# Causal attention and mixture-of-experts layer with shared expert, eight batches

A Trainium2 kernel in raw Bass, and a series of changes to it. Each change is traced through the code, then its result is given.

The kernel runs a causal attention block and then a routed mixture-of-experts block with a shared expert for eight batches. Python lists of timed tasks, cut into a prologue, a two-batch body that is looped three times and an epilogue, give SP, PE, ScalarE, GpSimd and VectorE one common order, so the attention of later batches overlaps the experts of earlier ones. Within a segment, semaphore waits computed from task numbers order producers, consumers, PSUM banks and SBUF halves such as those of `coef_b`; a task outside the segment has number 0 and gives no wait. Between segments the four compute engines drain, SP waits for outstanding DMAs, clears the semaphores and releases the engines through `seg_go`. The separate semaphore `last_stored` lets the last output store of a segment run on into the next one.

## The inputs

The reference program's inputs, by name, type and shape:

~~~text
L0_attn_x: float32 [8, 512, 128]
L0_attn_q_proj_weight: float32 [128, 128]
L0_attn_k_proj_weight: float32 [128, 128]
L0_attn_v_proj_weight: float32 [128, 128]
L0_attn_o_proj_weight: float32 [128, 128]
L0_ffn_router_w: float32 [64, 128]
L0_ffn_e_bias: float32 [64]
L0_ffn_Wg: float32 [64, 128, 64]
L0_ffn_Wu: float32 [64, 128, 64]
L0_ffn_Wd: float32 [64, 64, 128]
L0_ffn_SWg: float32 [128, 128]
L0_ffn_SWu: float32 [128, 128]
L0_ffn_SWd: float32 [128, 128]
~~~

## The kernel

This version passes the check below. Parts that the changes do not touch are left out, as marked.

~~~python
import math
from contextlib import ExitStack
import concourse.bass as bass
from concourse import mybir
F32 = mybir.dt.float32
F32R = mybir.dt.float32r
BF16 = mybir.dt.bfloat16
ALU = mybir.AluOpType
ACT = mybir.ActivationFunctionType
AX_X = mybir.AxisListType.X
P = 128
B, S, D = 8, 512, 128
NH, C = 16, 8
NT = S // P
E, I = 64, 64
PAIRS = E * I // P
SHARED = 0
UNITS = PAIRS + 1
NG = 8
GE = E // NG
TK_STEPS = 20
CONSTS = 5
TOPG, TOPK = 4, 8
ROUTE_SCALE = 2.5
EPS = 1e-5
HG = 4
GROUPS = NH // HG
SPLIT_BY_DVE = 3
CHUNKS = 5
PARTS = 3
QK_ROWS = PARTS * PARTS * C
STACK = 96
VW = C + 1
VPAD = NH * VW + 32 - VW
BIG = 3.0e38
FOUND = 1.0e38
HEAD_COLS = 1280
KB_AT = (0, 512, 1024, 896)
ST_PARTS = ((0,), (1, 3), (2,))
MX_PARTS = ((0, 1), (2,), (3,))
def attention_places(max_at, st_at, pace, proj_at, stack_at, tail_at, tk_pace):
    out = [(proj_at - 3.4, "ld", 0), (proj_at, "q", 0), (proj_at + 1, "k", 0), (proj_at + 2, "v", 0),
           (tail_at - 4, "ldtok", 0)]
    for step in range(2):
        out += [(proj_at + 0.5 + 0.4 * step, "qsplit", step),
                (proj_at + 1.5 + 0.4 * step, "ksplit", step)]
    for g in range(GROUPS):
        last = HG * (g + 1) * pace
        out += [(stack_at[g] + 0.02, "rs", g),
                (max_at + last + 0.42 * pace, "mT", g),
                (st_at + last + 0.1 * pace, "pv", g), (st_at + last + 0.42 * pace, "ot", g),
                (st_at + last + 0.54 * pace, "on", g)]
        for step in range(4):
            out.append((max_at + last + (0.12 * step - 0.12) * pace, "mn", 4 * g + step))
    for h in range(NH):
        for part, off in enumerate((0.05, 0.33, 0.55)):
            out.append((max_at + (h + off) * pace, "mx", 3 * h + part))
        for part, off in enumerate((0.2, 0.45, 0.7)):
            out.append((st_at + (h + off) * pace, "st", 3 * h + part))
        out.append((st_at + (h + 0.72) * pace, "mask", h))
    for after_tail, kind, i in ((0.1, "attT", 0), (1.1, "oproj", 0), (1.4, "ln", 0), (1.6, "ln", 1),
                                (1.8, "ln", 2), (2.15, "x1", 0), (2.8, "x1T", 0), (3.7, "router", 0)):
        out.append((tail_at + after_tail, kind, i))
    for step in range(TK_STEPS):
        out.append((tail_at + 4.1 + tk_pace * step, "tk", step))
    out.append((tail_at + 4.3 + tk_pace * TK_STEPS, "coefT", 0))
    out += [(max(-0.7, out[-1][0] + 0.1), "c", 0), (max(0.3, out[-1][0] + 0.2), "c", 1)]
    return out
STEADY = attention_places(-54, -43, 2, -60, (-57, -56.8, -51.9, -43.9), -10, 0.23)
PACKED = {0: attention_places(5, 12, 1, 0, (2.1, 2.2, 2.3, 2.4), 29, 0.15),
          1: attention_places(23, 31, 1, 14, (19, 23, 24.1, 28.1), 60, 0.15)}
BEYOND = 4.5
def moe_places():
    out = []
    for u in range(UNITS):
        out += [(u, "g", u), (u + 0.25, "u", u), (u + 0.3, "a", u), (u + 0.55, "b", u),
                (u + 2.2, "d", u)]
        if u != SHARED:
            out.append((u + 0.6, "h", u))
    for j in range(2, PAIRS // 2):
        out.append((2 * j - 1.35, "c", j))
    out += [(UNITS + 1.25, "fin", 0), (UNITS + 1.7, "finT", 0), (UNITS + 1.8, "ln", 3),
            (UNITS + 2.1, "ln", 4), (UNITS + 2.4, "ln", 5), (UNITS + 2.8, "finx", 0)]
    return out
def order(first_step, last_step, batches):
    out = []
    for n in batches:
        for at, kind, i in STEADY:
            if first_step <= math.floor(n + max((at - BEYOND) / UNITS, -2)) <= last_step:
                out.append((n * UNITS + at, kind, n, i))
        if first_step <= n <= last_step:
            out += [(n * UNITS + at, kind, n, i) for at, kind, i in moe_places()]
    return [(kind, n, i) for _, kind, n, i in sorted(out, key=lambda x: x[0])]
def prologue_order():
    here = set(order(-2, -1, range(B)))
    out = [(at, kind, n, i) for n in PACKED for at, kind, i in PACKED[n] if (kind, n, i) in here]
    assert len(out) == len(here)
    out += [(at, "wld", 0, j) for j, at in enumerate((-3, -2.9, 2.0, 2.41, 2.42))]
    out += [(at, "chunk", 0, j) for j, at in enumerate((2.21, 2.22, 2.23, 4, 5))]
    return [(kind, n, i) for _, kind, n, i in sorted(out, key=lambda x: x[0])]
BANK_SM = ("q", "k", "v", "mx", "mT")
BANK_O = ("pv", "ot", "attT", "oproj", "x1T", "router", "coefT", "finT")
LN = ("oproj", "finT")
class Segment:
    def __init__(self, tasks):
        self.tasks = tasks
        self.numbers = {}
        for kinds in (BANK_SM, BANK_O, LN, ("q", "k")) + tuple((k,) for k in {t[0] for t in tasks}):
            here = [t for t in tasks if t[0] in kinds]
            self.numbers[kinds] = {t: n + 1 for n, t in enumerate(here)}
    def nth(self, kinds, task):
        return self.numbers.get(kinds, {}).get(task, 0)
    def total(self, kinds):
        return len(self.numbers.get(kinds, {}))
def build(nc, x, xT, wqT, wkT, wvT, woT, rwT, bias, Wg, Wu, Wd, SWgu, SWd, ident, causal, out):
    x_tok = x.rearrange("(b t p) d -> b p t d", t=NT, p=P)
    out_tok = out.rearrange("(b t p) d -> b p t d", t=NT, p=P)
    q_rows_dram = nc.dram_tensor("q_rows_dram", [PARTS, PARTS, C, NH, S], BF16).ap()
    k_rows_dram = nc.dram_tensor("k_rows_dram", [PARTS, PARTS, C, NH, S], BF16).ap()
    coef_dram = nc.dram_tensor("coef_dram", [2, E, S], F32).ap()
    PRO = Segment(prologue_order())
    BODY = Segment(order(0, 1, range(B)))
    EPI = Segment(order(6, 7, range(B)))
    BODY_RUNS = (B - 2) // 2
    with ExitStack() as ctx:
        def sb(name, shape, dt=F32):
            return ctx.enter_context(nc.sbuf_tensor(name, shape, dt))
        def bank(name):
            return ctx.enter_context(nc.psum_tensor(name, [P, 512], F32))
        sems = []
        def sem(name):
            s = ctx.enter_context(nc.semaphore(name))
            sems.append(s)
            return s
        wg_hi, wg_lo = sb("wg_hi", [P, E * I], F32R), sb("wg_lo", [P, E * I], F32R)
        wu_hi, wu_lo = sb("wu_hi", [P, E * I], F32R), sb("wu_lo", [P, E * I], F32R)
        wd_sb = sb("wd_sb", [P, PAIRS * D])
        sgu_hi, sgu_lo = sb("sgu_hi", [P, 2 * P], F32R), sb("sgu_lo", [P, 2 * P], F32R)
        sd_sb = sb("sd_sb", [P, D])
# ... lines 140 to 188 left out
        ffn_T = sb("ffn_T", [P, S])
        out_sb = sb("out_sb", [P, NT, D])
        acc, pg, pu, ob = bank("acc"), bank("pg"), bank("pu"), bank("ob")
        sm_bank = bank("sm0"), bank("sm1")
# ... lines 193 to 202 left out
        maxrows_in = [sem(f"maxrows_in{g}") for g in range(GROUPS)]
        st_full, exp_done = sem("st_full"), sem("exp_done")
        probs_ready = sem("probs_ready")
        var_done, rstd_done, x1_done = sem("var_done"), sem("rstd_done"), sem("x1_done")
        x1hi_done, coef_done = sem("x1hi_done"), sem("coef_done")
        coef_stored = sem("coef_stored")
        c_in = [sem(f"c_in{j}") for j in range(2)]
        g_full, u_full, d_full = sem("g_full"), sem("u_full"), sem("d_full")
        tanh_done, a_done, b_done = sem("tanh_done"), sem("a_done"), sem("b_done")
        h_done = sem("h_done")
        acc_free = sem("acc_free")
        out_ready, out_stored = sem("out_ready"), sem("out_stored")
        dve_step = sem("dve_step")
        wqkv_in = sem("wqkv_in")
        w_in = sem("w_in")
        id_in = sem("id_in")
        split_in = [sem(f"split_in{j}") for j in range(CHUNKS)]
        hi_done = sem("hi_done")
        lo_done = sem("lo_done")
        waiting_free = sem("waiting_free")
        zero_done = sem("zero_done")
        const_done = sem("const_done")
        seg_done = ctx.enter_context(nc.semaphore("seg_done"))
        seg_go = ctx.enter_context(nc.semaphore("seg_go"))
        last_stored = ctx.enter_context(nc.semaphore("last_stored"))
        seg_ack = ctx.enter_context(nc.semaphore("seg_ack"))
        wide = E * I // 2
        waiting = probs[:, :, :].rearrange("p h c -> p (h c)")
        chunks = [(SWgu, sgu_hi[:, :], sgu_lo[:, :], hid[:, 0, 0:2 * P])]
        for cols, place in ((slice(0, wide), waiting), (slice(wide, 2 * wide), wd_sb)):
            chunks += [(Wg[:, cols], wg_hi[:, cols], wg_lo[:, cols], place[:, 0:wide]),
                       (Wu[:, cols], wu_hi[:, cols], wu_lo[:, cols], place[:, wide:2 * wide])]
        assert len(chunks) == CHUNKS
        small = [(wo_sb, woT), (rw_sb, rwT), (bias_sb, bias.unsqueeze(0).to_broadcast([P, E])), (sd_sb, SWd)]
        block = ctx.enter_context(nc.Block())
        def after(eng, seg, s, kinds, task, per=1):
            n = seg.nth(kinds, task)
            if n:
                eng.wait_ge(s, n * per)
        def bank_free(eng, seg, s, kinds, task, banks=1):
            n = seg.nth(kinds, task) - banks
            if n > 0:
                eng.wait_ge(s, n)
        def sm_of(seg, task):
            return sm_bank[seg.nth(BANK_SM, task) % 2]
        def group_nth(seg, kind, n, g):
            return sum(t[0] == kind and t[2] == g and t[1] <= n for t in seg.tasks)
        def end_segment(eng):
            eng.drain().then_inc(seg_done, 1)
            eng.wait_ge(seg_go, 1)
            eng.sem_inc(seg_ack, 1)
        def run(eng, tasks_of, last_too=False):
            tasks_of(PRO, 0)
            end_segment(eng)
            with eng.Fori(0, BODY_RUNS) as i:
                tasks_of(BODY, i * 2)
                end_segment(eng)
            tasks_of(EPI, 0)
        @block.sync
        def _(sp):
            for dst, src in ((wq_sb, wqT), (wk_sb, wkT), (wv_sb, wvT)):
                sp.dma_start(dst[:, :], src).then_inc(wqkv_in, 16)
            def tasks(seg, base):
                for kind, n, i in seg.tasks:
# ... lines 267 to 270 left out
                    if kind == "ld":
                        after(sp, seg, sm_full, BANK_SM, ("v", n - 1, 0))
                        sp.dma_start(xT_sb[:, :], xT[base + n]).then_inc(x_in, 16)
                    if kind == "ldtok":
                        after(sp, seg, ob_free, BANK_O, ("oproj", n - 1, 0))
                        sp.dma_start(xtok_sb[:, :, :], x_tok[base + n]).then_inc(xtok_in, 16)
                    if kind == "q" and seg is PRO and n == 0:
                        sp.dma_start(id_sb[:, :], ident).then_inc(id_in, 16)
                        sp.dma_start(hid[:, 2, :], causal).then_inc(id_in, 16)
                    if kind == "rs" and seg is PRO and (n, i) == (0, 0):
                        for dst, src in small:
                            sp.dma_start(dst[:, :], src).then_inc(w_in, 16)
                    if kind == "mT" and seg is PRO and (n, i) == (0, 1):
                        sp.wait_ge(lo_done, CHUNKS - SPLIT_BY_DVE)
                        sp.dma_start(wd_sb[:, :], Wd).then_inc(w_in, 16)
                    if kind in ("qsplit", "ksplit") and i == 1:
                        kind = kind[0]
                        after(sp, seg, parts_done, ("q", "k"), (kind, n, 0))
                        for g in range(GROUPS):
                            if seg.nth(("rs",), ("rs", n - 1, g)):
                                sp.wait_ge(stacked[g], 16 * 2 * group_nth(seg, "rs", n - 1, g))
                        for p in range(PARTS):
                            dst = q_rows_dram[p] if kind == "q" else k_rows_dram[:, p]
                            sp.dma_start(dst.rearrange("o c h t -> (c h) o t"),
                                         qk_parts[:, kind == "k", p, :].unsqueeze(1).to_broadcast([P, PARTS, S]))\
                                .then_inc(parts_stored, 16)
                    if kind == "rs" and seg is PRO and (n, i) == (0, 0):
                        sp.wait_ge(zero_done, 2)
                        sp.wait_ge(const_done, 1)
                    if kind == "rs":
                        after(sp, seg, parts_stored, ("q", "k"), ("k", n, 0), 16 * PARTS)
                        after(sp, seg, st_full, ("st",), ("st", n - 1, 3 * (HG * i + HG) - 1))
                        hs = slice(HG * i, HG * i + HG)
                        for stack, dram in ((q_stack, q_rows_dram), (k_stack, k_rows_dram)):
                            sp.dma_start(stack[0:QK_ROWS, hs, :], dram[:, :, :, hs].rearrange("a b c h t -> (a b c) h t"))\
                                .then_inc(stacked[i], 16)
                    if kind == "mT":
                        after(sp, seg, sm_free, BANK_SM, (kind, n, i))
                        dst = q_stack[QK_ROWS:QK_ROWS + PARTS, HG * i:HG * i + HG, :]
                        sp.dma_start(dst.rearrange("p h (t q) -> p (h t) q", q=P), max_rows[:, :])\
                            .then_inc(maxrows_in[i], 16)
                    if kind == "coefT":
                        after(sp, seg, ob_free, BANK_O, task)
                        sp.dma_start(coef_dram[par], coef_T[:, par, :]).then_inc(coef_stored, 16)
                    if kind == "c":
                        after(sp, seg, coef_stored, ("coefT",), ("coefT", n, 0), 16)
                        before = ("h", n, 2 * i - 2) if i >= 2 else ("h", n - 1, UNITS - 3 + 2 * i)
                        after(sp, seg, h_done, ("h",), before)
                        src = coef_dram[par, 4 * i:4 * i + 4].rearrange("(e j) t -> e (j t)", e=2)
                        sp.dma_start(coef_b[:, i % 2, :, :].rearrange("p j t -> p (j t)"),
                                     src.unsqueeze(0).to_broadcast([I, 2, 2 * S])).then_inc(c_in[i % 2], 16)
                    if kind == "finx":
                        after(sp, seg, out_ready, ("finx",), (kind, n, i))
                        if seg.nth(("finx",), task) == 1:
                            sp.sem_clear(last_stored)
                        sp.dma_start(out_tok[base + n], out_sb[:, :, :])\
                            .then_inc(last_stored if seg.nth(("finx",), task) == 2 else out_stored, 16)
            def finish(seg, last=False):
                if seg is PRO:
                    sp.wait_ge(w_in, 16 * (len(small) + 1))
                for s, kinds, per in ((x_in, ("ld",), 16), (xtok_in, ("ldtok",), 16),
                                      (parts_stored, ("q", "k"), 16 * PARTS),
                                      (coef_stored, ("coefT",), 16)):
                    if seg.total(kinds):
                        sp.wait_ge(s, seg.total(kinds) * per)
                for g in range(GROUPS):
                    for s, kind, per in ((stacked[g], "rs", 16 * 2), (maxrows_in[g], "mT", 16)):
                        many = sum(t[0] == kind and t[2] == g for t in seg.tasks)
                        if many:
                            sp.wait_ge(s, many * per)
                for half in range(2):
                    many = sum(t[0] == "c" and t[2] % 2 == half for t in seg.tasks)
                    if many:
                        sp.wait_ge(c_in[half], 16 * many)
                if seg.total(("finx",)):
                    sp.wait_ge(out_stored, 16)
                else:
                    sp.sem_inc(last_stored, 16)
                if last:
                    sp.wait_ge(last_stored, 16)
                    return
                sp.wait_ge(seg_done, 4)
                sp.sem_clear(range(sems[0].num, sems[-1].num + 1))
                sp.sem_clear(seg_done)
                sp.sem_inc(seg_go, 1)
                sp.wait_ge(seg_ack, 4)
                sp.sem_clear(seg_go)
                sp.sem_clear(seg_ack)
            tasks(PRO, 0)
            finish(PRO)
            with sp.Fori(0, BODY_RUNS) as i:
                tasks(BODY, i * 2)
                finish(BODY)
            tasks(EPI, 0)
            finish(EPI, last=True)
        @block.tensor
        def _(pe):
            def split_products(psum, hi, lo, par, first=True):
                pe.matmul(psum[:, :], hi, x1_hi[:, par, :], start=True, stop=False)
                pe.matmul(psum[:, :], hi, x1_lo[:, par, :], start=False, stop=False)
                return pe.matmul(psum[:, :], lo, x1_hi[:, par, :], start=False, stop=True)
            def tasks(seg, base):
                for kind, n, i in seg.tasks:
                    task = (kind, n, i)
                    par = n % 2
# ... lines 376 to 378 left out
                    if kind in BANK_O:
                        bank_free(pe, seg, ob_free, BANK_O, task)
                    if kind == "q" and seg is PRO and n == 0:
                        pe.wait_ge(wqkv_in, 16 * 3)
                    if kind == "mx" and seg is PRO and (n, i) == (0, 0):
                        pe.wait_ge(const_done, CONSTS)
                        pe.wait_ge(zero_done, 2)
                        pe.wait_ge(w_in, 16 * len(small))
                    if kind in ("q", "k"):
                        after(pe, seg, x_in, ("ld",), ("ld", n, 0), 16)
                        w = wq_sb if kind == "q" else wk_sb
                        pe.matmul(sm[:, :], w[:, :], xT_sb[:, :], start=True, stop=True).then_inc(sm_full, 1)
                    if kind == "v":
# ... lines 392 to 395 left out
                    if kind == "mx":
                        h, part = divmod(i, 3)
                        if i % (3 * HG) == 0 and seg.nth(("rs",), ("rs", n, h // HG)):
                            pe.wait_ge(stacked[h // HG], 16 * 2 * group_nth(seg, "rs", n, h // HG))
                        col = 0
# ... lines 401 to 411 left out
                    if kind == "st":
                        h, part = divmod(i, 3)
                        if i % (3 * HG) == 0 and seg.nth(("mT",), ("mT", n, h // HG)):
                            pe.wait_ge(maxrows_in[h // HG], 16 * group_nth(seg, "mT", n, h // HG))
                        bank_free(pe, seg, exp_done, ("st",), task, banks=2)
# ... lines 417 to 444 left out
                    if kind == "oproj" or kind == "router":
                        lhs, rhs, wide = (ev, wo_sb, D) if kind == "oproj" else (x1T, rw_sb, E)
                        for t in range(NT):
                            mm = pe.matmul(ob[:, t * wide:(t + 1) * wide], lhs[:, t * P:(t + 1) * P], rhs[:, :],
                                           start=True, stop=True)
                        mm.then_inc(ob_full, 1)
                    if kind == "coefT":
                        after(pe, seg, coef_done, ("coefT",), task)
                        for t in range(NT):
                            mm = pe.transpose(ob[0:E, t * P:(t + 1) * P], chosen[:, t, :], id_sb[:, :])
                        mm.then_inc(ob_full, 1)
                    if kind == "g":
                        bank_free(pe, seg, a_done, ("g",), task)
                        after(pe, seg, ob_free, BANK_O, ("x1T", n, 0))
                        w = slice((i - 1) * P, i * P)
                        hi, lo = (sgu_hi[:, 0:P], sgu_lo[:, 0:P]) if i == SHARED else (wg_hi[:, w], wg_lo[:, w])
                        split_products(pg, hi, lo, par).then_inc(g_full, 1)
                    if kind == "u":
                        bank_free(pe, seg, b_done, ("u",), task)
                        w = slice((i - 1) * P, i * P)
                        hi, lo = (sgu_hi[:, P:2 * P], sgu_lo[:, P:2 * P]) if i == SHARED else (wu_hi[:, w], wu_lo[:, w])
                        split_products(pu, hi, lo, par).then_inc(u_full, 1)
                    if kind == "d":
                        if i == SHARED:
                            after(pe, seg, b_done, ("b",), ("b", n, i))
                            after(pe, seg, acc_free, ("fin",), ("fin", n - 1, 0))
                        else:
                            after(pe, seg, h_done, ("h",), ("h", n, i))
                        w = sd_sb[:, :] if i == SHARED else wd_sb[:, (i - 1) * D:i * D]
                        pe.matmul(acc[:, :], w, hid[:, i % 3, :], start=(i == 0), stop=(i == UNITS - 1))\
                            .then_inc(d_full, 1)
            run(pe, tasks)
        @block.scalar
        def _(act):
            def tasks(seg, base):
                for kind, n, i in seg.tasks:
                    task = (kind, n, i)
                    par = n % 2
# ... lines 483 to 490 left out
                    if kind == "st":
                        h, part = divmod(i, 3)
                        after(act, seg, st_full, ("st",), task)
                        if seg is PRO and (n, i) == (0, 0):
                            act.wait_ge(waiting_free, SPLIT_BY_DVE)
                        if part == 0 and h % HG == 0:
                            before = ("pv", n, h // HG - 1) if h else ("pv", n - 1, GROUPS - 1)
                            after(act, seg, ob_full, BANK_O, before)
# ... lines 499 to 529 left out
        def _(pool):
            pool.memset(k_stack[64:STACK, :, :], 1.0).then_inc(zero_done, 1)
            pool.wait_ge(zero_done, 1)
            pool.memset(v_sb[:, :, :, :], 0.0).then_inc(zero_done, 1)
            def tasks(seg, base):
                for kind, n, i in seg.tasks:
                    task = (kind, n, i)
# ... lines 537 to 551 left out
                    if kind == "h":
# ... lines 553 to 556 left out
                        if many and seg.nth(("c",), ("c", n, half)):
                            pool.wait_ge(c_in[half % 2], 16 * many)
                        pool.tensor_tensor(hid[:, i % 3, :], hid[:, i % 3, :], coef_b[:, half % 2, j, :], ALU.mult)\
                            .then_inc(h_done, 1)
            run(pool, tasks)
        @block.vector
        def _(dve):
            steps = [0]
            last_of = {}
            def done(ins, chain):
                steps[0] += 1
                ins.then_inc(dve_step, 1)
                last_of[chain] = steps[0]
            def ready(chain):
                if chain in last_of:
                    dve.wait_ge(dve_step, last_of[chain])
# ... lines 573 to 579 left out
            def add_residual(seg, task, x_in):
                after(dve, seg, ob_full, BANK_O, task)
                dve.tensor_tensor(y[:, :, :].rearrange("p t d -> p (t d)"), ob[:, :],
                                  x_in.rearrange("p t d -> p (t d)"), ALU.add).then_inc(ob_free, 1)
# ... lines 584 to 597 left out
            def normalise(seg, task, dst, s):
                after(dve, seg, rstd_done, LN, task)
                for t in range(NT):
                    last = dve.tensor_scalar(dst[:, t, :], y[:, t, :], mv[:, t, 0:1], rstd[:, t:t + 1],
                                             ALU.subtract, ALU.mult)
                last.then_inc(s, 1)
            sfc_groups = sfc[:, :].rearrange("p (g e) -> p g e", e=GE)
            def pairs_of(ap, many):
                both = ap[:, 0:many].rearrange("p (g e) -> p g e", e=2)
                return both[:, :, 0], both[:, :, 1]
            def merge(many, hi, lo, hi_out, lo_out):
                m = many // 2
                dve.tensor_tensor(merge_tmp[:, 0:m], *pairs_of(lo, many), ALU.max)
                dve.tensor_tensor(hi_out[:, 0:m], *pairs_of(hi, many), ALU.max)
                return dve.tensor_tensor(lo_out[:, 0:m], *pairs_of(hi, many), ALU.min)
            def merge_rest(many, lo_out):
                m = many // 2
                return dve.tensor_tensor(lo_out[:, 0:m], lo_out[:, 0:m], merge_tmp[:, 0:m], ALU.max)
            def each_tile(f):
                for t in range(NT):
                    last = f(t)
                return last
            def routing_step(i):
# ... lines 621 to 651 left out
                elif i == 13:
                    last = each_tile(lambda t: dve.max(e_top[:, t, :], sfc[:, t * E:(t + 1) * E]))
                elif i == 14:
                    last = each_tile(lambda t: dve.match_replace(chosen[:, t, :], e_top[:, t, :],
# ... lines 656 to 663 left out
                elif i == 18:
                    last = dve.reciprocal(w_sum[:, :], w_sum[:, :])
                else:
                    dve.scalar_tensor_tensor(chosen[:, :, :], chosen[:, :, :], 0.5 * ROUTE_SCALE,
                                             w_sum[:, :].unsqueeze(2).to_broadcast([P, NT, E]),
# ... lines 669 to 671 left out
            def tasks(seg, base):
                steps[0] = 0
                last_of.clear()
                for kind, n, i in seg.tasks:
                    task = (kind, n, i)
                    par = n % 2
                    if kind == "chunk" and i < SPLIT_BY_DVE:
                        _, hi, lo, place = chunks[i]
                        dve.wait_ge(hi_done, i + 1)
# ... lines 681 to 686 left out
                    if kind in ("qsplit", "ksplit"):
                        parts = qk_parts[:, kind == "ksplit"]
                        if i == 0:
                            after(dve, seg, sm_free, BANK_SM, (kind[0], n, 0))
                            done(dve.tensor_copy(parts[:, 1, :], rest[:, :]), kind)
                        else:
                            ready(kind)
                            dve.tensor_tensor(parts[:, 2, :], rest[:, :], parts[:, 1, :], ALU.subtract)\
                                .then_inc(parts_done, 1)
                    if kind == "v" and seg is PRO and n == 0:
                        dve.wait_ge(zero_done, 2)
                        for half in range(2):
                            ones = v_sb[:, half, :, 0:NH * VW].rearrange("p t (h e) -> p t h e", e=VW)[:, :, :, C]
                            last = dve.memset(ones, 1.0)
                        last.then_inc(const_done, 1)
# ... lines 702 to 707 left out
                    if kind == "mx":
# ... lines 709 to 711 left out
                        for qb in MX_PARTS[part]:
                            wide = (qb + 1) * P
                            last = dve.tensor_tensor_reduce(
                                out=max_out[:, seg.nth(BANK_SM, task) % 2, col:col + wide],
                                in0=sm_of(seg, task)[:, col:col + wide], in1=causal_sb[:, S - wide:S],
                                scale=1.0, scalar=-BIG, op0=ALU.add, op1=ALU.max,
                                accum_out=row_max[:, h // HG % 2, h % HG, qb:qb + 1])
                            col += wide
                        last.then_inc(sm_free, 1)
                    if kind == "mn":
# ... lines 722 to 730 left out
                        elif step == 2:
                            ready("mn")
                            done(dve.tensor_copy(max_parts[:, 1, :], max_rest[:, :]), "mn")
                        else:
                            ready("mn")
                            dve.tensor_tensor(max_parts[:, 2, :], max_rest[:, :], max_parts[:, 1, :],
                                              ALU.subtract).then_inc(maxparts_done, 1)
                    if kind == "mT":
                        after(dve, seg, sm_full, BANK_SM, task)
                        before = ("mT", n, i - 1) if i else ("mT", n - 1, GROUPS - 1)
                        if seg.nth(("mT",), before):
                            dve.wait_ge(maxrows_in[before[2]], 16 * group_nth(seg, *before))
                        dve.tensor_copy(max_rows[:, :], sm_of(seg, task)[0:PARTS * HG * NT, 0:P // 2].bitcast(BF16))\
# ... lines 744 to 757 left out
                    if kind == "ln":
                        norm_step(seg, i % 3, ("oproj" if i < 3 else "finT", n, 0))
                    if kind == "x1":
                        normalise(seg, ("oproj", n, 0), x1[:, par], x1_done)
                    if kind == "x1T":
                        after(dve, seg, x1hi_done, ("x1T",), task)
                        dve.tensor_tensor(x1_lo[:, par, :], ob[:, :], x1_hi[:, par, :].bitcast(F32),
                                          ALU.subtract).then_inc(ob_free, 1)
                    if kind == "tk":
                        if i == 0:
                            after(dve, seg, ob_free, BANK_O, ("router", n, 0))
                        else:
                            ready("tk")
                        routing_step(i)
                    if kind == "a":
                        after(dve, seg, tanh_done, ("g",), ("g", n, i))
                        dve.scalar_tensor_tensor(hid[:, i % 3, :], hid[:, i % 3, :], 1.0, pg[:, :],
                                                 ALU.add, ALU.mult).then_inc(a_done, 1)
                    if kind == "b":
                        after(dve, seg, a_done, ("a",), ("a", n, i))
                        after(dve, seg, u_full, ("u",), ("u", n, i))
                        if i == SHARED:
                            ins = dve.scalar_tensor_tensor(hid[:, i % 3, :], hid[:, i % 3, :], 0.5, pu[:, :],
                                                           ALU.mult, ALU.mult)
                        else:
                            ins = dve.tensor_tensor(hid[:, i % 3, :], hid[:, i % 3, :], pu[:, :], ALU.mult)
                        ins.then_inc(b_done, 1)
                    if kind == "finT":
                        add_residual(seg, task, x1[:, par])
                    if kind == "finx":
                        dve.wait_ge(last_stored if seg.nth(("finx",), task) == 1 else out_stored, 16)
                        normalise(seg, ("finT", n, 0), out_sb, out_ready)
            run(dve, tasks)
def kernel(**inputs):
    import numpy as np
    import concourse.bacc as bacc
    from concourse.bass_utils import run_bass_kernel_spmd
    a = {k.removeprefix("L0_attn_").removeprefix("L0_ffn_"): np.asarray(v) for k, v in inputs.items()}
    quads = {k: a[k].reshape(E // 4, 2, 2, *a[k].shape[1:]) for k in ("Wg", "Wu", "Wd")}
    arrays = {
        "x": a["x"].reshape(B * S, D),
        "xT": a["x"].transpose(0, 2, 1),
        **{f"w{n}T": a[f"{n}_proj_weight"].reshape(NH, C, D).transpose(1, 0, 2).reshape(D, D).T for n in "qk"},
         "wvT": a["v_proj_weight"].T,
        "woT": a["o_proj_weight"].T, "rwT": a["router_w"].T, "bias": a["e_bias"],
        "Wg": quads["Wg"].transpose(3, 0, 2, 4, 1).reshape(D, E * I),
        "Wu": quads["Wu"].transpose(3, 0, 2, 4, 1).reshape(D, E * I),
        "Wd": quads["Wd"].transpose(3, 1, 0, 2, 4).reshape(P, PAIRS * D),
        "SWgu": np.concatenate([a["SWg"], a["SWu"]], axis=1), "SWd": a["SWd"],
        "ident": np.eye(P, dtype=np.float32),
        "causal": np.where(np.arange(S)[None, :] > np.arange(P)[:, None] + S - P, -BIG, 0.0).astype(np.float32),
    }
    arrays = {k: np.ascontiguousarray(v) for k, v in arrays.items()}
    nc = bacc.Bacc("TRN2", target_bir_lowering=False, num_devices=1)
    aps = {k: nc.dram_tensor(f"in_{k}", v.shape, mybir.dt.from_np(v.dtype), kind="ExternalInput").ap()
           for k, v in arrays.items()}
    out = nc.dram_tensor("out_0", (B * S, D), F32, kind="ExternalOutput").ap()
    build(nc, out=out, **aps)
    r = run_bass_kernel_spmd(nc, [{f"in_{k}": v for k, v in arrays.items()}], core_ids=[0])
    return r.results[0]["out_0"].reshape(B, S, D)
~~~

## The check

Each version is built for the chip and then run in the instruction-level simulator with its race detector on. The run must end, and the outputs must be finite and agree with the reference within bounds. A version can fail by a data race (a PSUM bank conflict among them), a semaphore race, a deadlock, NaN or inf, wrong values, a read of memory that it has not written, or a refusal by the build. The simulator fills memory that was never written with NaN and refuses most reads of bytes that still belong to an earlier tile.

## Change 1, to the kernel above

~~~diff
--- before.py
+++ after.py
@@ -69,7 +69,7 @@
 STEADY = attention_places(-54, -43, 2, -60, (-57, -56.8, -51.9, -43.9), -10, 0.23)
 PACKED = {0: attention_places(5, 12, 1, 0, (2.1, 2.2, 2.3, 2.4), 29, 0.15),
           1: attention_places(23, 31, 1, 14, (19, 23, 24.1, 28.1), 60, 0.15)}
-BEYOND = 4.5
+BEYOND = 2.5
 def moe_places():
     out = []
     for u in range(UNITS):
@@ -77,8 +77,8 @@
                 (u + 2.2, "d", u)]
         if u != SHARED:
             out.append((u + 0.6, "h", u))
-    for j in range(2, PAIRS // 2):
-        out.append((2 * j - 1.35, "c", j))
+    for j in range(PAIRS // 2):
+        out.append((2 * j - 1.35 if j else -0.7, "c", j))
     out += [(UNITS + 1.25, "fin", 0), (UNITS + 1.7, "finT", 0), (UNITS + 1.8, "ln", 3),
             (UNITS + 2.1, "ln", 4), (UNITS + 2.4, "ln", 5), (UNITS + 2.8, "finx", 0)]
     return out
@@ -86,7 +86,7 @@
     out = []
     for n in batches:
         for at, kind, i in STEADY:
-            if first_step <= math.floor(n + max((at - BEYOND) / UNITS, -2)) <= last_step:
+            if first_step <= math.floor(n + (at - BEYOND) / UNITS) <= last_step:
                 out.append((n * UNITS + at, kind, n, i))
         if first_step <= n <= last_step:
             out += [(n * UNITS + at, kind, n, i) for at, kind, i in moe_places()]
@@ -224,7 +224,6 @@
         const_done = sem("const_done")
         seg_done = ctx.enter_context(nc.semaphore("seg_done"))
         seg_go = ctx.enter_context(nc.semaphore("seg_go"))
-        last_stored = ctx.enter_context(nc.semaphore("last_stored"))
         seg_ack = ctx.enter_context(nc.semaphore("seg_ack"))
         wide = E * I // 2
         waiting = probs[:, :, :].rearrange("p h c -> p (h c)")
@@ -321,16 +320,13 @@
                                      src.unsqueeze(0).to_broadcast([I, 2, 2 * S])).then_inc(c_in[i % 2], 16)
                     if kind == "finx":
                         after(sp, seg, out_ready, ("finx",), (kind, n, i))
-                        if seg.nth(("finx",), task) == 1:
-                            sp.sem_clear(last_stored)
-                        sp.dma_start(out_tok[base + n], out_sb[:, :, :])\
-                            .then_inc(last_stored if seg.nth(("finx",), task) == 2 else out_stored, 16)
+                        sp.dma_start(out_tok[base + n], out_sb[:, :, :]).then_inc(out_stored, 16)
             def finish(seg, last=False):
                 if seg is PRO:
                     sp.wait_ge(w_in, 16 * (len(small) + 1))
                 for s, kinds, per in ((x_in, ("ld",), 16), (xtok_in, ("ldtok",), 16),
                                       (parts_stored, ("q", "k"), 16 * PARTS),
-                                      (coef_stored, ("coefT",), 16)):
+                                      (coef_stored, ("coefT",), 16), (out_stored, ("finx",), 16)):
                     if seg.total(kinds):
                         sp.wait_ge(s, seg.total(kinds) * per)
                 for g in range(GROUPS):
@@ -338,16 +334,7 @@
                         many = sum(t[0] == kind and t[2] == g for t in seg.tasks)
                         if many:
                             sp.wait_ge(s, many * per)
-                for half in range(2):
-                    many = sum(t[0] == "c" and t[2] % 2 == half for t in seg.tasks)
-                    if many:
-                        sp.wait_ge(c_in[half], 16 * many)
-                if seg.total(("finx",)):
-                    sp.wait_ge(out_stored, 16)
-                else:
-                    sp.sem_inc(last_stored, 16)
                 if last:
-                    sp.wait_ge(last_stored, 16)
                     return
                 sp.wait_ge(seg_done, 4)
                 sp.sem_clear(range(sems[0].num, sems[-1].num + 1))
@@ -785,7 +772,7 @@
                     if kind == "finT":
                         add_residual(seg, task, x1[:, par])
                     if kind == "finx":
-                        dve.wait_ge(last_stored if seg.nth(("finx",), task) == 1 else out_stored, 16)
+                        after(dve, seg, out_stored, ("finx",), ("finx", n - 1, 0), 16)
                         normalise(seg, ("finT", n, 0), out_sb, out_ready)
             run(dve, tasks)
 def kernel(**inputs):
~~~

The change sets `BEYOND` to 2.5, drops the clamp in `order`, emits every `c` in `moe_places` while `attention_places` still emits `c` 0 and 1, replaces `last_stored` with `out_stored`, and drops the `c_in` waits from `finish`. Two things are to be checked: whether every `c_in` increment lands before `finish` clears it, and whether any two loads into one half of `coef_b` are ordered.

`attention_places` puts `c` 0 at -0.7 and `c` 1 at 0.3. floor((at - 2.5) / 33) is -1 for both, so batch 0's two loads belong to `PRO`, where `PACKED[0]` places them at 36.4 and 36.5. Each adds 16 to its `c_in`. The pool waits on `c_in` in its `h` task, but `PRO` covers steps -2 and -1 and gets no `h`. `finish(PRO)` waits for `w_in`, `x_in`, `xtok_in`, `parts_stored`, `coef_stored`, `stacked` and `maxrows_in`, then for four engine drains. None of these covers the two loads, so `sp.sem_clear(range(...))` resets `c_in[0]` while its 16 may still be due. An increment landing afterwards would count towards `BODY`'s loads.

`BODY` opens with batch 0's `c` 0 again, whose `before`, `("h", -1, 30)`, has number 0, so nothing orders it after the `PRO` load into that half. `("c", 1, 0)` also stands twice at 32.3, both behind `h` number 30. This second fault lies in `BODY`; the clear that ends `PRO` is met first.

Verdict: it fails with a semaphore race.

Result: the version failed with a semaphore race.

~~~text
SemaphoreRace: SP (I-158) clears semaphore 127:c_in0 from 16 to 0 but is not ordered after these increments of it, which may then land after it:
  SP (I-141) (incremented it to 16)
~~~

## Change 2, to the kernel above

~~~diff
--- before.py
+++ after.py
@@ -77,8 +77,8 @@
                 (u + 2.2, "d", u)]
         if u != SHARED:
             out.append((u + 0.6, "h", u))
-    for j in range(2, PAIRS // 2):
-        out.append((2 * j - 1.35, "c", j))
+    for j in range(PAIRS // 2):
+        out.append((2 * j - 1.35 if j else -0.7, "c", j))
     out += [(UNITS + 1.25, "fin", 0), (UNITS + 1.7, "finT", 0), (UNITS + 1.8, "ln", 3),
             (UNITS + 2.1, "ln", 4), (UNITS + 2.4, "ln", 5), (UNITS + 2.8, "finx", 0)]
     return out
~~~

The change makes `moe_places` emit `c` for every `j` from 0, at -0.7 for the first, while `attention_places` still emits `c` 0 and 1. Two things are to be checked: whether each DMA into a half of `coef_b` is ordered after any earlier DMA into that half, and whether the pool's `c_in` wait before `h` covers every load of the half it reads.

For `c` 0 in `STEADY`, (-0.7 - 4.5) / 33 floors to step n-1, while `moe_places` emits it in step n. `PRO` loads batch 0's copy once, and `finish` waits for its `c_in`, so that seam holds. `BODY` covers steps 0 and 1 and therefore lists `("c", 1, 0)` twice, both at 33 - 0.7 = 32.3. Batch 0's even loads, j = 0 to 14, have by then brought `c_in[0]` to 8 x 16 = 128. Both copies have `before` equal to `("h", 0, 30)`, so each waits for `h_done` 30 and writes `coef_b[:, 0, :, :]`. The first raises `c_in[0]` to 144; the second goes out on the same two waits, with none for 144. The two writes are unordered.

The pool's `c_in` wait belongs to `h` of batch 1, from 34.6 on. It holds back a multiply, and both loads are issued before it, so it cannot order one against the other. `c` 1 is doubled too, at 33.3 and 33.65, and is met later. Both copies carry equal bytes, so this overlap alone would leave the same values on a chip.

Verdict: it fails with a data race.

Result: the version failed with a data race.

~~~text
RaceCondition: Single-core race (core 0)
WRITE(coef_b) without proper synchronization with prior op WRITE(coef_b) that updates c_in0 to 144, but this WRITE only waited on c_in0 >= 128 since its last clear or decrement (16 increments before that are not counted). Both are SDMA packets (numbered per (queue, engine) ring, over the whole run, in the order their producers registered them): prior is packets on HWDGE queue of SP (qSPDynamicHW) engines 0,1,2,3,4,5,6,7,8,9,10,11,12,13,14,15 (#92 on engine 0); current is packets on HWDGE queue of SP (qSPDynamicHW) engines 0,1,2,3,4,5,6,7,8,9,10,11,12,13,14,15 (#93 on engine 0): same ring (engi [cut]
[cut]
~~~

## Change 3, to the kernel above

~~~diff
--- before.py
+++ after.py
@@ -64,12 +64,11 @@
     for step in range(TK_STEPS):
         out.append((tail_at + 4.1 + tk_pace * step, "tk", step))
     out.append((tail_at + 4.3 + tk_pace * TK_STEPS, "coefT", 0))
-    out += [(max(-0.7, out[-1][0] + 0.1), "c", 0), (max(0.3, out[-1][0] + 0.2), "c", 1)]
     return out
 STEADY = attention_places(-54, -43, 2, -60, (-57, -56.8, -51.9, -43.9), -10, 0.23)
 PACKED = {0: attention_places(5, 12, 1, 0, (2.1, 2.2, 2.3, 2.4), 29, 0.15),
           1: attention_places(23, 31, 1, 14, (19, 23, 24.1, 28.1), 60, 0.15)}
-BEYOND = 4.5
+BEYOND = 2.5
 def moe_places():
     out = []
     for u in range(UNITS):
@@ -77,8 +76,8 @@
                 (u + 2.2, "d", u)]
         if u != SHARED:
             out.append((u + 0.6, "h", u))
-    for j in range(2, PAIRS // 2):
-        out.append((2 * j - 1.35, "c", j))
+    for j in range(PAIRS // 2):
+        out.append((2 * j - 1.35 if j else -0.7, "c", j))
     out += [(UNITS + 1.25, "fin", 0), (UNITS + 1.7, "finT", 0), (UNITS + 1.8, "ln", 3),
             (UNITS + 2.1, "ln", 4), (UNITS + 2.4, "ln", 5), (UNITS + 2.8, "finx", 0)]
     return out
@@ -86,7 +85,7 @@
     out = []
     for n in batches:
         for at, kind, i in STEADY:
-            if first_step <= math.floor(n + max((at - BEYOND) / UNITS, -2)) <= last_step:
+            if first_step <= math.floor(n + (at - BEYOND) / UNITS) <= last_step:
                 out.append((n * UNITS + at, kind, n, i))
         if first_step <= n <= last_step:
             out += [(n * UNITS + at, kind, n, i) for at, kind, i in moe_places()]
@@ -224,7 +223,6 @@
         const_done = sem("const_done")
         seg_done = ctx.enter_context(nc.semaphore("seg_done"))
         seg_go = ctx.enter_context(nc.semaphore("seg_go"))
-        last_stored = ctx.enter_context(nc.semaphore("last_stored"))
         seg_ack = ctx.enter_context(nc.semaphore("seg_ack"))
         wide = E * I // 2
         waiting = probs[:, :, :].rearrange("p h c -> p (h c)")
@@ -321,16 +319,13 @@
                                      src.unsqueeze(0).to_broadcast([I, 2, 2 * S])).then_inc(c_in[i % 2], 16)
                     if kind == "finx":
                         after(sp, seg, out_ready, ("finx",), (kind, n, i))
-                        if seg.nth(("finx",), task) == 1:
-                            sp.sem_clear(last_stored)
-                        sp.dma_start(out_tok[base + n], out_sb[:, :, :])\
-                            .then_inc(last_stored if seg.nth(("finx",), task) == 2 else out_stored, 16)
+                        sp.dma_start(out_tok[base + n], out_sb[:, :, :]).then_inc(out_stored, 16)
             def finish(seg, last=False):
                 if seg is PRO:
                     sp.wait_ge(w_in, 16 * (len(small) + 1))
                 for s, kinds, per in ((x_in, ("ld",), 16), (xtok_in, ("ldtok",), 16),
                                       (parts_stored, ("q", "k"), 16 * PARTS),
-                                      (coef_stored, ("coefT",), 16)):
+                                      (coef_stored, ("coefT",), 16), (out_stored, ("finx",), 16)):
                     if seg.total(kinds):
                         sp.wait_ge(s, seg.total(kinds) * per)
                 for g in range(GROUPS):
@@ -338,16 +333,7 @@
                         many = sum(t[0] == kind and t[2] == g for t in seg.tasks)
                         if many:
                             sp.wait_ge(s, many * per)
-                for half in range(2):
-                    many = sum(t[0] == "c" and t[2] % 2 == half for t in seg.tasks)
-                    if many:
-                        sp.wait_ge(c_in[half], 16 * many)
-                if seg.total(("finx",)):
-                    sp.wait_ge(out_stored, 16)
-                else:
-                    sp.sem_inc(last_stored, 16)
                 if last:
-                    sp.wait_ge(last_stored, 16)
                     return
                 sp.wait_ge(seg_done, 4)
                 sp.sem_clear(range(sems[0].num, sems[-1].num + 1))
@@ -785,7 +771,7 @@
                     if kind == "finT":
                         add_residual(seg, task, x1[:, par])
                     if kind == "finx":
-                        dve.wait_ge(last_stored if seg.nth(("finx",), task) == 1 else out_stored, 16)
+                        after(dve, seg, out_stored, ("finx",), ("finx", n - 1, 0), 16)
                         normalise(seg, ("finT", n, 0), out_sb, out_ready)
             run(dve, tasks)
 def kernel(**inputs):
~~~

The change emits every `c` from `moe_places` alone, sets `BEYOND` to 2.5, drops the clamp in `order`, replaces `last_stored` with `out_stored`, and drops the `c_in` waits from `finish`. Two things are to be checked: whether every `c` load is waited for by an `h` of its own segment before `c_in` is cleared, and whether `out_stored` protects `out_sb` within and across segments.

With its line gone from `attention_places`, `c` comes from `moe_places` alone, in the step that also emits the batch's 32 `h` tasks. `PRO` thus has no `c`, and `BODY` has 8 loads per half and batch. Load j from 2 on waits for `h` 2j-2, and loads 0 and 1 wait for `h` 30 and 32 of the batch before where the segment holds it, so a half is refilled only behind its reader, which itself stands behind `pool.wait_ge(c_in[half % 2], 16 * many)`. The last loads, at 26.65 and 28.65, precede `h` 29 to 32. The pool drains after those, and `sp.wait_ge(seg_done, 4)` stands before the clear.

A segment with experts has two `finx`. The second finds `("finx", n - 1, 0)` as number 1 and waits for `out_stored` 16; the first has no wait. `finish` waits for 32 before the clear and `seg_go`, so `out_sb` has been read when the next segment starts, and the epilogue does so before `return`. Without the clamp the earliest task, `ld` at -63.4, gives -65.9 / 33 = -1.997, still above -2. The step rises with the sort key, so a task that `BEYOND` shifts stays in or after its producer's segment, and at a seam the drains and the totals of `stacked` and `maxrows_in` cover it.

Verdict: it passes the check.

Result: the version passed the check.

## Change 4, to the kernel above

~~~diff
--- before.py
+++ after.py
@@ -785,7 +785,7 @@
                     if kind == "finT":
                         add_residual(seg, task, x1[:, par])
                     if kind == "finx":
-                        dve.wait_ge(last_stored if seg.nth(("finx",), task) == 1 else out_stored, 16)
+                        after(dve, seg, out_stored, ("finx",), ("finx", n - 1, 0), 16)
                         normalise(seg, ("finT", n, 0), out_sb, out_ready)
             run(dve, tasks)
 def kernel(**inputs):
~~~

The change makes the vector engine's `finx` wait on `out_stored` for the previous batch's `finx` in the same segment, where it waited on `last_stored` or `out_stored`. Two things are to be checked: whether the previous segment's last store has finished reading `out_sb` before a segment's first `finx` writes it, and whether `sp.sem_clear(last_stored)` comes after that store's increment.

The second store of a segment increments `last_stored`, while of the two `finish` waits for `out_stored` 16 alone unless `last` is set. In the next segment the first `finx` looks up the batch before, gets number 0, and `after` emits no wait. Before that `finx`, SP has issued the batch's `c` loads 2 to 15 on the same queue. The store spans 128 partitions and a load pairs 128 partitions with 64 broadcast rows, so both use 16 engines. The Trainium skill's page "DMA: Bandwidth & Descriptors" states that an engine's semaphore increment lands only after every earlier write from that engine. Full `c` loads therefore mean that the store and its increments have landed. `h` waits for `c_in`, `d` for `h_done`, and `finx` normalises the sum of those products, so `out_sb` is free.

SP waits for `out_ready` of that same `finx` before `sp.sem_clear(last_stored)`, so the clear follows those increments. Ahead of the first `BODY` pass the 16 came from SP's own `sp.sem_inc(last_stored, 16)`. In `EPI` the clear precedes the second store, so `sp.wait_ge(last_stored, 16)` counts that store.

Verdict: it passes the check.

Result: the version passed the check.

## Change 5, to the kernel above

~~~diff
--- before.py
+++ after.py
@@ -69,7 +69,7 @@
 STEADY = attention_places(-54, -43, 2, -60, (-57, -56.8, -51.9, -43.9), -10, 0.23)
 PACKED = {0: attention_places(5, 12, 1, 0, (2.1, 2.2, 2.3, 2.4), 29, 0.15),
           1: attention_places(23, 31, 1, 14, (19, 23, 24.1, 28.1), 60, 0.15)}
-BEYOND = 4.5
+BEYOND = 2.5
 def moe_places():
     out = []
     for u in range(UNITS):
~~~

The change lowers `BEYOND` from 4.5 to 2.5, which shifts the point in `STEADY` where a batch's tasks pass from one segment to the next. Two things are to be checked: whether the `mx`, `mn`, `mT`, `st` and `mask` tasks that change segment keep their dependences across the seam, and whether `c` 0 and 1 still follow `coefT` and precede the `h` tasks that read `coef_b`.

The step cut moves from -28.5 to -30.5, so tasks in between go one step later: `mx` of head 12 (-29.9 to -28.9), `mn` 8 to 11, `mT` 2 (-29.16), `st` 19, 20 and 21, and `mask` 6. The step is floor((33n + at - 2.5) / 33), which rises with the sort key, so no such task lands ahead of its producer. At a seam the four engines drain into `seg_done`, and `finish` waits for the totals of `stacked` and `maxrows_in` before `seg_go`. For odd n `mx` of head 12 finds `rs` 3 (-43.88) outside its segment, covered by that wait; for even n they share one, and PE waits for `stacked`. `mT` 2 now shares a segment with `st` 24 (-26.6), where `pe.wait_ge(maxrows_in[h // HG], ...)` applies.

`coefT` at -1.1 and `c` at -0.7 and 0.3 all floor to step n-1 with either constant. SP waits for `coef_stored` before both of these loads. The first `h`, at 1.6, is in step n. For odd n that is the same segment, with the pool's `c_in` wait; for even n it is the next one, and `finish` has waited for `c_in[half]`.

Verdict: it passes the check.

Result: the version passed the check.

## Change 6, on top of change 3

~~~diff
--- before.py
+++ after.py
@@ -325,7 +325,7 @@
                     sp.wait_ge(w_in, 16 * (len(small) + 1))
                 for s, kinds, per in ((x_in, ("ld",), 16), (xtok_in, ("ldtok",), 16),
                                       (parts_stored, ("q", "k"), 16 * PARTS),
-                                      (coef_stored, ("coefT",), 16), (out_stored, ("finx",), 16)):
+                                      (coef_stored, ("coefT",), 16)):
                     if seg.total(kinds):
                         sp.wait_ge(s, seg.total(kinds) * per)
                 for g in range(GROUPS):
~~~

The change removes `out_stored` from the semaphores whose totals `finish` waits for. Two things are to be checked: whether both output stores of a segment have incremented `out_stored` before `sp.sem_clear` resets it, and whether the segment's last store has finished reading `out_sb` before the next segment's first `finx` writes it.

`BODY` holds two `finx`, at 35.8 and 68.8, and each store adds 16 to `out_stored`. The first 16 is waited for by the vector engine's second `finx`, whose `("finx", n - 1, 0)` has number 1. The second store is SP's last DMA of the segment. After issuing it SP enters `finish`, which waits for `x_in`, `xtok_in`, `parts_stored`, `coef_stored`, `stacked` and `maxrows_in`, all raised by other DMAs, and for `seg_done` 4, the drains of the compute engines. None covers that store, so `sp.sem_clear` takes `out_stored` to 0 while the step from 16 to 32 may still be due. Landing late, it would satisfy the next segment's wait for 16 before that segment's first store is done.

For `out_sb`, the next segment's first `finx` has no wait, but its sum depends on `c` loads issued later on the same 16 engines, and the Trainium skill's DMA page puts their increments after the store's writes. The buffer is covered; the semaphore is not. In `EPI`, `return` also leaves the final store unawaited, which lies beyond the first clear of `BODY`.

Verdict: it fails with a semaphore race.

Result: the version failed with a semaphore race.

~~~text
SemaphoreRace: SP (I-365) clears semaphore 138:out_stored from 32 to 0 but is not ordered after these increments of it, which may then land after it:
  SP (I-351) (incremented it to 32)
~~~
